# A change to a kernel

A Trainium2 kernel in raw Bass for eight cores. Each change is traced through the code before it is run; then its result is given, and at the end why.

## The inputs

From the reference program:

~~~python
kernel_name = 'mk_sandwich_d1_jaxref_1024_ee0b01'
def setup_inputs(seed: int = 0):
    np.random.seed(seed)
    _w = jnp.asarray
    def _L0_attn_setup():
        import jax, jax.numpy as jnp
        import numpy as np
        DIM = 1024
        def _circ_conv(x, key):
            D = x.shape[-1]
            return jnp.fft.irfft(jnp.fft.rfft(x, axis=-1) * jnp.fft.rfft(key), n=D, axis=-1)
        def _circ_corr(x, key):
            D = x.shape[-1]
            return jnp.fft.irfft(jnp.fft.rfft(x, axis=-1) * jnp.conj(jnp.fft.rfft(key)), n=D, axis=-1)
        key = jax.random.key(seed)
        k0, k1, k2 = jax.random.split(key, 3)
        B, T, D = (4, 2048, DIM)
        x = jax.random.normal(k0, (B, T, D), dtype=jnp.float32)
        bind_key = jax.random.normal(k1, (D,), dtype=jnp.float32) * 0.02
        unbind_key = jax.random.normal(k2, (D,), dtype=jnp.float32) * 0.02
        gate = jnp.ones((1,), dtype=jnp.float32)
        decay = jnp.asarray(0.9, dtype=jnp.float32)
        return {'x': x, 'bind_key': bind_key, 'unbind_key': unbind_key, 'gate': gate, 'decay': decay}
    _L0_attn_in = _L0_attn_setup()
    def _L0_ffn_setup():
        import jax, jax.numpy as jnp
        import numpy as np
        DIM = 1024
        HIDDEN = 3072
        SCALE = 1.0 / 127.0
        def _dequant(w_int, dtype):
            return w_int.astype(dtype) * jnp.asarray(SCALE, dtype)
        key = jax.random.key(seed)
        k_x, k_g, k_u, k_d = jax.random.split(key, 4)
        x = jax.random.normal(k_x, (4, 2048, DIM), dtype=jnp.float32)
        w_gate = jax.random.randint(k_g, (HIDDEN, DIM), -127, 128, dtype=jnp.int32)
        w_up = jax.random.randint(k_u, (HIDDEN, DIM), -127, 128, dtype=jnp.int32)
        w_down = jax.random.randint(k_d, (DIM, HIDDEN), -127, 128, dtype=jnp.int32)
        return {'x': x, 'w_gate': w_gate, 'w_up': w_up, 'w_down': w_down}
    _L0_ffn_in = _L0_ffn_setup()
    _d = {
        "L0_attn_x": _L0_attn_in["x"],
        "L0_attn_bind_key": _L0_attn_in["bind_key"],
        "L0_attn_unbind_key": _L0_attn_in["unbind_key"],
        "L0_attn_gate": _L0_attn_in["gate"],
        "L0_attn_decay": _L0_attn_in["decay"],
        "L0_ffn_w_gate": _L0_ffn_in["w_gate"],
        "L0_ffn_w_up": _L0_ffn_in["w_up"],
        "L0_ffn_w_down": _L0_ffn_in["w_down"],
    }
    _x0 = _d["L0_attn_x"]
    _d["L0_attn_x"] = jax.random.normal(jax.random.fold_in(jax.random.key(seed), 1), (8, 2048, 1024), dtype=_x0.dtype)
    del _x0
    return _d
~~~

## The kernel

This version passes the check below. Lines that stand in the diff are not repeated here, as marked.

~~~python
import numpy as np
from contextlib import ExitStack
import concourse.bass as bass
import concourse.mybir as mybir
from concourse.bass_utils import run_bass_kernel_spmd
F32 = mybir.dt.float32
F16 = mybir.dt.float16
BF16 = mybir.dt.bfloat16
I32 = mybir.dt.int32
AF = mybir.ActivationFunctionType
ALU = mybir.AluOpType
TN = 16
ND = 8
NH = 24
NSLOT = 3
EPS = 1e-5
INV_D = 1.0 / 1024.0
INV127 = 1.0 / 127.0
class Prog:
    def __init__(self, nc, es):
        self.nc, self.es = nc, es
        self.q = {k: [] for k in ("tensor", "vector", "scalar", "gpsimd", "sync")}
        self.sem, self.val, self.seen = {}, {}, {}
        for k in ("tensor", "vector", "scalar", "gpsimd"):
            self.new_sem(k)
    def new_sem(self, name):
        self.sem[name] = self.es.enter_context(self.nc.semaphore("s_" + name))
        self.val[name] = 0
    def wait(self, eng, *toks):
        for tok in toks:
            if tok is None:
                continue
            if isinstance(tok, list):
                self.wait(eng, *tok)
                continue
            name, v = tok
            if self.seen.get((eng, name), 0) >= v:
                continue
            self.seen[(eng, name)] = v
            self.q[eng].append(lambda e, s=self.sem[name], v=v: e.wait_ge(s, v))
    def put(self, eng, fn, *toks, sig=True):
        self.wait(eng, *toks)
        if not sig:
            self.q[eng].append(fn)
            return None
        self.val[eng] += 1
        self.q[eng].append(lambda e, f=fn, s=self.sem[eng]: f(e).then_inc(s, 1))
        return (eng, self.val[eng])
    def dma(self, eng, out, in_, name, *toks):
        if name not in self.sem:
            self.new_sem(name)
        self.wait(eng, *toks)
        self.val[name] += 16
        self.q[eng].append(lambda e, o=out, i=in_, s=self.sem[name]: e.dma_start(out=o, in_=i).then_inc(s, 16))
        return (name, self.val[name])
# ... lines 56 to 64 stand in the diff
    wdt = nc.dram_tensor("wdt", [128, NH * 1024], I32, kind="ExternalInput")
    out = nc.dram_tensor("out", [TN, 128, 1024], F32, kind="ExternalOutput")
    es = ExitStack()
    P = Prog(nc, es)
    top = [16512]
    def at(name, cols, dt, nbytes, off=None):
        if off is None:
            off = top[0]
            top[0] += (nbytes + 31) // 32 * 32
        return nc.alloc_sbuf_tensor_at(name, [128, cols], dt, offset=off), off
    X = [at(f"x{t}", 1024, F32, 4096)[0] for t in range(TN)]
    X2T, _ = at("x2t", 8192, BF16, 16384)
    H, HOFF = [], []
    for e in range(NH):
        h, o = at(f"h{e}", 1024, BF16, 2048)
        H.append(h)
        HOFF.append(o)
    WD, _ = at("wd", NH * 1024, BF16, NH * 2048)
    WGU, WOFF = [], []
    for i in range(NSLOT):
        wt, o = at(f"wgu{i}", 2048, BF16, 4096)
        WGU.append(wt)
        WOFF.append(o)
    V = [at(f"v{i}", 1024, F32, 4096)[0] for i in range(2)]
    X2S, _ = at("x2s", 1024, BF16, 2048)
    SIL = [at(f"sil{i}", 512, BF16, 1024)[0] for i in range(2)]
    G, _ = at("g", 1408, BF16, 2816)
    PW, _ = at("pw", 512, F32, 2048)
    L, _ = at("l", 512, F16, 1024)
    IDN, _ = at("idn", 128, BF16, 256)
    STA, _ = at("sta", 12 * 8, F32, 48 * 8)
# ... lines 96 to 111 stand in the diff
    X2S1, _ = at("x2s1", 1024, BF16, 2048, HOFF[4])
    ps = lambda n, cols, dt: es.enter_context(nc.psum_tensor(n, [128, cols], dt))
# ... lines 114 to 148 stand in the diff
    sq = [None] * TN
    lna = [None] * TN
    x1 = [None] * TN
    c2 = [None] * TN
    sqx = [None] * TN
    ln2 = [None] * TN
# ... lines 155 to 202 stand in the diff
            off = (512 * fc - 128 * a) % 1024
# ... lines 204 to 210 stand in the diff
            retr[t], ln1[t], x1[t - 2] if t >= 2 else None)
# ... lines 212 to 240 stand in the diff
            lna[t], sq[t])
# ... lines 242 to 254 stand in the diff
        old = (x2t[t - 2] if t >= 2 else None) if t < 8 else (x2t[t - 1] if t > 8 else sqx[15])
        x2[t] = P.put("scalar", lambda e: e.activation(
            x2_buf(t)[:], X[t][:], AF.Identity, bias=NB3[:, t:t + 1], scale=R3[:, t:t + 1]), ln2[t], old)
    def x2t_mm(t):
        for d in range(ND):
            x2t[t] = P.put("tensor", lambda e, d=d: e.transpose(
                PT[:, 128 * d:128 * d + 128], x2_buf(t)[:, 128 * d:128 * d + 128], IDN[:]),
                x2[t], ld_idn, free["pt"], sig=(d == ND - 1))
    def evt_op(t, eng, *toks):
        dst = X2T[:].rearrange("p (d t) -> p d t", d=ND)[:, :, 128 * (t % 8):128 * (t % 8) + 128]
        src = PT[:].rearrange("p (d t) -> p d t", d=ND)
        if eng == "scalar":
            evt[t] = P.put("scalar", lambda e: e.activation(dst, src, AF.Identity, bias=0.0, scale=1.0), x2t[t], *toks)
        else:
            evt[t] = P.put("vector", lambda e: e.tensor_copy(dst, src), x2t[t], *toks)
        free["pt"] = evt[t]
    wload = [None] * NH
# ... lines 272 to 279 stand in the diff
    SR = [(PA, 0, "pa0"), (PA, 1, "pa1"), (PS, 0, "ps")]
    def sbank(i):
# ... lines 282 to 359 stand in the diff
                yield e, c
# ... lines 361 to 416 stand in the diff
    def down(hf, tl):
        t = 8 * hf + tl
        pair, keys = dnp[tl % 3]
        c = tl // 4
        ends = []
        for fc in range(2):
            for e in range(NH):
                tok = P.put("tensor", lambda e_, fc=fc, e=e: e_.matmul(
                    pair[:, 512 * fc:512 * fc + 512], H[e][:, 128 * tl:128 * tl + 128],
                    WD[:, 1024 * e + 512 * fc:1024 * e + 512 * fc + 512], start=(e == 0), stop=(e == NH - 1)),
                    ht[(hf, e, c)], wd_tok[e // 4], [free[k] for k in keys], sig=(e == NH - 1))
            ends.append(tok)
            if hf == 0 and fc == 0:
                x2t_mm(8 + tl)
                evt_op(8 + tl, "scalar", dn_start)
        dn_end[(hf, tl)] = ends[1]
        P.put("vector", lambda e: e.bn_stats(STA[:, 12 * (t % 8):12 * (t % 8) + 6], pair[:, 0:512]), ends[0], sig=False)
# ... lines 434 to 462 stand in the diff
        down(1, tl)
    P.wait("sync", store)
    with nc.Block() as block:
        @block.sync
        def _(e):
            for f in P.q["sync"]:
                f(e)
        @block.gpsimd
        def _(e):
            for f in P.q["gpsimd"]:
                f(e)
        @block.vector
        def _(e):
            for f in P.q["vector"]:
                f(e)
        @block.scalar
        def _(e):
            for f in P.q["scalar"]:
                f(e)
        @block.tensor
        def _(e):
            for f in P.q["tensor"]:
                f(e)
    es.close()
    return nc
def kernel(L0_attn_x, L0_attn_bind_key, L0_attn_unbind_key, L0_attn_gate, L0_attn_decay,
           L0_ffn_w_gate, L0_ffn_w_up, L0_ffn_w_down):
    x = np.ascontiguousarray(np.asarray(L0_attn_x), dtype=np.float32)
    b = np.asarray(L0_attn_bind_key)
    u = np.asarray(L0_attn_unbind_key)
    gate = np.asarray(L0_attn_gate).reshape(1)
    decay = np.asarray(L0_attn_decay).reshape(())
    wg = np.asarray(L0_ffn_w_gate)
# ... lines 496 to 506 stand in the diff
    wgt = wg.reshape(NH, 128, ND, 128).transpose(0, 3, 2, 1).reshape(NH, 128, 1024)
    wut = wu.reshape(NH, 128, ND, 128).transpose(0, 3, 2, 1).reshape(NH, 128, 1024)
    wgu_h = np.ascontiguousarray(np.concatenate([wgt, wut], axis=2))
    wdt = np.ascontiguousarray(wd.T.reshape(NH, 128, 1024).transpose(1, 0, 2).reshape(128, NH * 1024))
    nc = build_nc()
# ... lines 512 to 518 stand in the diff
    return np.stack([res.results[c]["out"].reshape(2048, 1024) for c in range(8)], axis=0)
~~~

## The check

Each version is built for the chip and then run in the instruction-level simulator with its race detector on. The run must end, and the outputs must be finite and agree with the reference within bounds. A version can fail by a data race, a semaphore race, a deadlock, NaN or inf, wrong values, a read of memory that it has not written, or a refusal by the build. The simulator fills memory that was never written with NaN and refuses most reads of bytes that still belong to an earlier tile. The race detector takes semaphore waits and drains, with what follows from them, as order. Queue order serves between TensorE's matmuls and transposes, except in the row-tile case below; on another engine it does not order a compute instruction's write after an earlier compute instruction's read, whatever the distance. It also counts as data races, when nothing orders them, two engines on one PSUM bank and 32-partition quadrant, reads included; two matmuls from different row tiles of one tiling mode into one bank and quadrant; and two Pool instructions in which different Q7 cores both read or both write the same 16 partitions, the cores being counted from each operand's start partition. A wait on an engine's compute instruction covers its earlier compute instructions. Most reads of SBUF or PSUM bytes last written under another tensor's name are refused, padding included.

## Change 1, to the kernel above

~~~diff
--- before.py
+++ after.py
@@ -56,9 +56,9 @@
 def build_nc():
     nc = bass.Bass("TRN2", target_bir_lowering=False)
     xin = nc.dram_tensor("xin", [TN, 128, 1024], F32, kind="ExternalInput")
-    hbi = nc.dram_tensor("hbi", [128, 1920], F32, kind="ExternalInput")
-    hui = nc.dram_tensor("hui", [128, 1024], F32, kind="ExternalInput")
-    csti = nc.dram_tensor("csti", [128, 1536], F16, kind="ExternalInput")
+    hki = nc.dram_tensor("hki", [128, 789], F32, kind="ExternalInput")
+    csti = nc.dram_tensor("csti", [128, 640], F16, kind="ExternalInput")
+    cspi = nc.dram_tensor("cspi", [128, 512], F16, kind="ExternalInput")
     idni = nc.dram_tensor("idni", [128, 128], BF16, kind="ExternalInput")
     scai = nc.dram_tensor("scai", [128, 2], F32, kind="ExternalInput")
     wgu = nc.dram_tensor("wgu", [NH, 128, 2048], I32, kind="ExternalInput")
@@ -96,16 +96,17 @@
     MV, _ = at("mv", 2 * TN, F32, 8 * TN)
     col = lambda n, w=TN: at(n, w, F32, 4 * w)[0]
     SCA, SIG, LND, S8 = col("sca", 2), col("sig", 1), col("lnd", 1), col("s8", 8)
-    NHF, Z = col("nhf", 1), col("z", 1)
-    R1, NMX, NB1 = col("r1"), col("nmx"), col("nb1")
-    SV, SQV, R2, C2 = col("sv"), col("sqv"), col("r2"), col("c2")
+    Z, NHF = col("z", 1), col("nhf", 1)
+    R1, NB1, NB1S, NMXS = col("r1"), col("nb1"), col("nb1s"), col("nmxs")
+    SV, SQV, R2, NC2 = col("sv"), col("sqv"), col("r2"), col("nc2")
     SX, SQX, R3, NB3 = col("sx"), col("sqx"), col("r3"), col("nb3")
-    TA, TB, TC = col("ta"), col("tb"), col("tc")
+    MA, TA, MB, TB, GF = col("ma"), col("ta"), col("mb"), col("tb"), col("gf")
     assert top[0] <= 229368, top[0]
     LF, _ = at("lf", 512, F32, 2048, HOFF[0])
-    CST, _ = at("cst", 1536, F16, 3072, HOFF[1])
-    HB, _ = at("hb", 1920, BF16, 3840, WOFF[1])
-    HU, _ = at("hu", 1024, BF16, 2048, WOFF[2])
+    CST, _ = at("cst", 640, F16, 1280, HOFF[1])
+    CSP, _ = at("csp", 512, F16, 1024, HOFF[2])
+    HK, _ = at("hk", 789, BF16, 1578, HOFF[3])
+    WARM, _ = at("warm", 512, BF16, 1024, HOFF[5])
     XH = [[at(f"xh{c}_{i}", 1024, F16, 2048, HOFF[b + i])[0] for i in range(4)] for c, b in enumerate((20, 12, 20, 20))]
     ZT = [at(f"zt{c}", 4096, BF16, 8192, HOFF[b])[0] for c, b in enumerate((16, 8, 16, 16))]
     JNK = [at(f"jnk{i}", 1024, BF16, 2048, HOFF[6 + i])[0] for i in range(2)]
@@ -114,35 +115,44 @@
     PA, PB, PC = ps("pa", 1024, F32), ps("pb", 1024, F32), ps("pc", 1024, F32)
     PS = ps("psc", 512, F32)
     PT = ps("pt", 1024, BF16)
+    ld_hk = P.dma("gpsimd", HK[:], hki[:, :], "hk")
+    ld_sca = P.dma("scalar", SCA[:], scai[:, :], "sca")
     ld_cst = P.dma("scalar", CST[:], csti[:, :], "cst")
-    ld_sca = P.dma("scalar", SCA[:], scai[:, :], "sca")
     ld_idn = P.dma("scalar", IDN[:], idni[:, :], "idn")
-    ld_hu = P.dma("gpsimd", HU[:], hui[:, :], "hu")
-    ld_hb = P.dma("gpsimd", HB[:], hbi[:, :], "hb")
-    ld_x = [P.dma("sync", X[t][:], xin[t, :, :], f"x{t}") for t in range(TN)]
+    ld_csp = P.dma("scalar", CSP[:], cspi[:, :], "csp")
+    ld_x = []
+    for t in range(TN):
+        ld_x.append(P.dma("sync", X[t][:], xin[t, :, :], f"x{t}", ld_x[t - 3] if t >= 3 else None))
+    ms_w = P.put("vector", lambda e: e.memset(WARM[:], 0.0))
     ms_nh = P.put("gpsimd", lambda e: e.memset(NHF[:], -0.5))
     ms_z = P.put("vector", lambda e: e.memset(Z[:], 0.0))
+    free = {n: None for n in ("pa0", "pa1", "pb0", "pb1", "pc", "ps", "pt")}
+    def warm(n):
+        for i in range(n):
+            free["pb0"] = P.put("tensor", lambda e: e.matmul(
+                PB[:, 0:512], WARM[:, 0:128], WARM[:], start=True, stop=True), ms_w, sig=(i == n - 1))
     t = P.put("scalar", lambda e: e.activation(SIG[:], SCA[:, 0:1], AF.Sigmoid, bias=Z[:], scale=1.0), ld_sca, ms_z)
     t = P.put("vector", lambda e: e.tensor_scalar(SIG[:], SIG[:], 1e-18, None, ALU.max), t)
     t = P.put("scalar", lambda e: e.activation(LND[:], SIG[:], AF.Ln, bias=Z[:], scale=1.0), t)
-    t = P.put("scalar", lambda e: e.activation(LF[:], CST[:, 0:512], AF.Exp, bias=Z[:], scale=LND[:]), t, ld_cst)
-    tk_pw = P.put("scalar", lambda e: e.activation(PW[:], CST[:, 512:1024], AF.Exp, bias=Z[:], scale=LND[:]))
-    tk_l = P.put("vector", lambda e: e.tensor_tensor(L[:], LF[:], CST[:, 1024:1536], ALU.mult), t)
-    t = None
+    tk_lf = P.put("scalar", lambda e: e.activation(LF[:], CST[:, 0:512], AF.Exp, bias=Z[:], scale=LND[:]), t, ld_cst)
+    warm(10)
     for fc in range(2):
         for a in range(ND):
-            t = P.put("tensor", lambda e, fc=fc, a=a: e.matmul(
-                PC[:, 512 * fc:512 * fc + 512], HU[:, 128 * a:128 * a + 128],
-                HB[:, 128 * a + 512 * fc:128 * a + 512 * fc + 512], start=(a == 0), stop=(a == ND - 1)),
-                ld_hu, ld_hb, sig=(a == ND - 1))
-    pe_g = t
+            pe_g = P.put("tensor", lambda e, fc=fc, a=a: e.matmul(
+                PC[:, 512 * fc:512 * fc + 512], HK[:, 135 * fc + a:135 * fc + a + 128],
+                HK[:, 270 + a:270 + a + 512], start=(a == 0), stop=(a == ND - 1)),
+                ld_hk, sig=(a == ND - 1))
+    warm(10)
     P.put("scalar", lambda e: e.activation(G[:, 0:1024], PC[:], AF.Identity, bias=0.0, scale=SCA[:, 1:2]), pe_g)
     tk_g = P.put("scalar", lambda e: e.activation(G[:, 1024:1408], PC[:, 0:384], AF.Identity, bias=0.0, scale=SCA[:, 1:2]))
+    free["pc"] = tk_g
     st = [None] * TN
     ln1 = [None] * TN
+    ln1s = [None] * TN
     xh = [None] * TN
     scan = [[None] * ND for _ in range(4)]
     zt = [[None] * ND for _ in range(4)]
+    zt0 = None
     s8 = [None] * 4
     retr = [None] * TN
     vv = [None] * TN
@@ -155,48 +165,73 @@
     x2 = [None] * TN
     x2t = [None] * TN
     evt = [None] * TN
-    free = {n: None for n in ("pa0", "pa1", "pb0", "pb1", "pc", "ps", "pt")}
-    free["pc"] = tk_g
     def ln_stats(t):
         P.put("vector", lambda e: e.bn_stats(STA[:, 12 * (t % 8):12 * (t % 8) + 6], X[t][:, 0:512]), ld_x[t], sig=False)
         a = P.put("vector", lambda e: e.bn_stats(STA[:, 12 * (t % 8) + 6:12 * (t % 8) + 12], X[t][:, 512:1024]))
         st[t] = P.put("vector", lambda e: e.bn_aggr(MV[:, 2 * t:2 * t + 2], STA[:, 12 * (t % 8):12 * (t % 8) + 12]), a)
-    def power(dst, src, *toks):
-        return P.put("gpsimd", lambda e: e.tensor_tensor(dst, src, NHF[:], ALU.pow), *toks)
     def ts(dst, src, s1, s2, op0, op1, *toks):
         return P.put("gpsimd", lambda e: e.tensor_scalar(dst, src, s1, s2, op0, op1), *toks)
+    def rpow(dst, src, s1, op0, *toks):
+        return P.put("gpsimd", lambda e: e.scalar_tensor_tensor(dst, src, s1, NHF[:], op0, ALU.pow), ms_nh, *toks)
     def ln1_small(t):
         c = slice(t, t + 1)
-        a = ts(TA[:, c], MV[:, 2 * t + 1:2 * t + 2], EPS, 1.0, ALU.add, ALU.mult, st[t])
-        b = ts(NMX[:, c], MV[:, 2 * t:2 * t + 1], -1.0, 1.0, ALU.mult, ALU.mult)
-        a = power(R1[:, c], TA[:, c], a, ms_nh)
-        ln1[t] = ts(NB1[:, c], NMX[:, c], R1[:, c], 1.0, ALU.mult, ALU.mult, a, b)
-    def xhat(t):
+        a = rpow(R1[:, c], MV[:, 2 * t + 1:2 * t + 2], EPS, ALU.add, st[t])
+        ln1[t] = ts(NB1[:, c], MV[:, 2 * t:2 * t + 1], R1[:, c], -1.0, ALU.mult, ALU.mult, a)
+    def ln1_shift(t):
+        c = slice(t, t + 1)
+        ts(NMXS[:, c], MV[:, 2 * t:2 * t + 1], -1.0 / 32, 1.0, ALU.mult, ALU.mult)
+        ln1s[t] = ts(NB1S[:, c], NB1[:, c], 1.0 / 32, 1.0, ALU.mult, ALU.mult, ln1[t])
+    def xhat(t, eng="gpsimd"):
         ch, i = t // 4, t % 4
         old = scan[0][ND - 1] if ch == 2 else (scan[2][ND - 1] if ch == 3 else None)
-        xh[t] = P.put("gpsimd", lambda e: e.tensor_scalar(
-            XH[ch][i][:], X[t][:], R1[:, t:t + 1], NB1[:, t:t + 1], ALU.mult, ALU.add), ln1[t], old)
+        if eng == "scalar":
+            xh[t] = P.put("scalar", lambda e: e.activation(
+                XH[ch][i][:], X[t][:], AF.Identity, bias=NB1[:, t:t + 1], scale=R1[:, t:t + 1]), ln1[t], old)
+        else:
+            xh[t] = P.put("gpsimd", lambda e: e.tensor_scalar(
+                XH[ch][i][:], X[t][:], R1[:, t:t + 1], NB1[:, t:t + 1], ALU.mult, ALU.add), ln1[t], old)
     def scan_mm(ch, d, bank, key):
         for sg in range(4):
             scan[ch][d] = P.put("tensor", lambda e, sg=sg: e.matmul(
                 bank[:, 128 * sg:512], XH[ch][sg][:, 128 * d:128 * d + 128], L[:, 0:512 - 128 * sg],
                 start=(sg == 0), stop=(sg == 3), skip_group_check=True),
                 tk_l, xh[4 * ch + sg], free[key], sig=(sg == 3))
-    def scan_ev(ch, d, bank, key, eng="vector"):
+    def scan_ev(ch, d, bank, key):
         dst = ZT[ch][:, 512 * d:512 * d + 512]
         old = retr[3] if ch == 2 else (retr[11] if ch == 3 else None)
-        if ch == 0 and eng == "scalar":
-            zt[ch][d] = P.put("scalar", lambda e: e.activation(dst, bank[:], AF.Identity, bias=0.0, scale=1.0), scan[ch][d])
-        elif ch == 0:
-            zt[ch][d] = P.put("vector", lambda e: e.tensor_copy(dst, bank[:]), scan[ch][d])
-        else:
-            zt[ch][d] = P.put("vector", lambda e: e.scalar_tensor_tensor(
-                dst, PW[:], S8[:, d:d + 1], bank[:], ALU.mult, ALU.add), scan[ch][d], tk_pw, s8[ch - 1], old)
+        zt[ch][d] = P.put("vector", lambda e: e.scalar_tensor_tensor(
+            dst, PW[:], S8[:, d:d + 1], bank[:], ALU.mult, ALU.add), scan[ch][d], tk_pw, s8[ch - 1], old)
         free[key] = zt[ch][d]
         if d == ND - 1 and ch < 3:
-            s8[ch] = P.put("vector", lambda e: e.tensor_copy(
-                S8[:].rearrange("p (d o) -> p d o", o=1),
-                ZT[ch][:].rearrange("p (d t) -> p d t", d=ND)[:, :, 511:512]), zt[ch])
+            s8_op(ch, zt[ch])
+    def s8_op(ch, toks):
+        s8[ch] = P.put("vector", lambda e: e.tensor_copy(
+            S8[:].rearrange("p (d o) -> p d o", o=1),
+            ZT[ch][:].rearrange("p (d t) -> p d t", d=ND)[:, :, 511:512]), toks)
+    def scan_first():
+        for d in range(ND):
+            tok = P.put("tensor", lambda e, d=d: e.matmul(
+                PA[:, 128 * d:128 * d + 128], XH[0][0][:, 128 * d:128 * d + 128], L[:, 0:128],
+                start=True, stop=True), tk_l, xh[0], sig=(d == ND - 1))
+        z = P.put("scalar", lambda e: e.activation(
+            ZT[0][:].rearrange("p (d t) -> p d t", d=ND)[:, :, 0:128], PA[:].rearrange("p (d t) -> p d t", d=ND),
+            AF.Identity, bias=0.0, scale=1.0), tok)
+        free["pa0"] = free["pa1"] = z
+        return z
+    def scan_next(d, bank, key, eng):
+        for sg in range(4):
+            lo, off = (0, 128) if sg == 0 else (128 * sg - 128, 0)
+            tok = P.put("tensor", lambda e, sg=sg, lo=lo, off=off: e.matmul(
+                bank[:, lo:384], XH[0][sg][:, 128 * d:128 * d + 128], L[:, off:off + 384 - lo],
+                start=(sg == 0), stop=(sg == 3), skip_group_check=True),
+                tk_l, xh[sg], free[key], sig=(sg == 3))
+        scan[0][d] = tok
+        dst = ZT[0][:, 512 * d + 128:512 * d + 512]
+        if eng == "scalar":
+            zt[0][d] = P.put("scalar", lambda e: e.activation(dst, bank[:, 0:384], AF.Identity, bias=0.0, scale=1.0), tok)
+        else:
+            zt[0][d] = P.put("vector", lambda e: e.tensor_copy(dst, bank[:, 0:384]), tok)
+        free[key] = zt[0][d]
     def retr_mm(t, fc, pair, keys):
         ch, i = t // 4, t % 4
         for a in range(ND):
@@ -204,7 +239,7 @@
             retr[t] = P.put("tensor", lambda e, a=a, off=off: e.matmul(
                 pair[:, 512 * fc:512 * fc + 512], ZT[ch][:, 512 * a + 128 * i:512 * a + 128 * i + 128],
                 G[:, off:off + 512], start=(a == 0), stop=(a == ND - 1)),
-                zt[ch][a], tk_g, [free[k] for k in keys], sig=(a == ND - 1))
+                zt0 if t == 0 else zt[ch][a], tk_g, [free[k] for k in keys], sig=(a == ND - 1))
     def v_op(t, pair, keys):
         vv[t] = P.put("vector", lambda e: e.scalar_tensor_tensor(
             V[t % 2][:], X[t][:], R1[:, t:t + 1], pair[:], ALU.mult, ALU.add, accum_out=SV[:, t:t + 1]),
@@ -212,29 +247,21 @@
         for k in keys:
             free[k] = vv[t]
     jtok = [None, None, None]
+    jseq = []
     def junk(t):
         i = len(jseq) % 2 if t < 8 else 2
         jseq.append(i)
         return i, (JNK[i] if i < 2 else X2S)
-    jseq = []
     def sq_op(t):
         i, jnk = junk(t)
         jtok[i] = sq[t] = P.put("scalar", lambda e: e.activation(
-            jnk[:], V[t % 2][:], AF.Square, bias=NB1[:, t:t + 1], scale=1.0, accum_out=SQV[:, t:t + 1]),
-            vv[t], x2t[6] if t >= 8 else None, jtok[i])
-    def rstd_small(t, s, s2, shift, rdst, *toks):
+            jnk[:], V[t % 2][:], AF.Square, bias=NB1S[:, t:t + 1], scale=1.0 / 32, accum_out=SQV[:, t:t + 1]),
+            vv[t], ln1s[t], x2t[6] if t >= 8 else None, jtok[i])
+    def lna_small(t):
         c = slice(t, t + 1)
-        a = ts(TA[:, c], s[:, c], INV_D, shift[:, c], ALU.mult, ALU.add, *toks)
-        b = ts(TB[:, c], TA[:, c], TA[:, c], -1.0, ALU.mult, ALU.mult, a)
-        b = ts(TC[:, c], s2[:, c], INV_D, TB[:, c], ALU.mult, ALU.add, b)
-        b = ts(TC[:, c], TC[:, c], EPS, 1.0, ALU.add, ALU.mult, b)
-        return power(rdst[:, c], TC[:, c], b), a
-    def lna_small(t):
-        lna[t], _ = rstd_small(t, SV, SQV, NB1, R2, sq[t], vv[t])
-    def c2_small(t):
-        c = slice(t, t + 1)
-        a = ts(TB[:, c], SV[:, c], -INV_D, 1.0, ALU.mult, ALU.mult, lna[t])
-        c2[t] = ts(C2[:, c], TB[:, c], R2[:, c], 1.0, ALU.mult, ALU.mult, a)
+        a = ts(MA[:, c], SV[:, c], INV_D, NB1[:, c], ALU.mult, ALU.add, vv[t])
+        a = ts(TA[:, c], MA[:, c], MA[:, c], EPS, ALU.mult, ALU.subtract, a)
+        lna[t] = rpow(R2[:, c], SQV[:, c], TA[:, c], ALU.subtract, a, sq[t])
     def x1_op(t):
         x1[t] = P.put("vector", lambda e: e.scalar_tensor_tensor(
             X[t][:], V[t % 2][:], R2[:, t:t + 1], X[t][:], ALU.mult, ALU.add, accum_out=SX[:, t:t + 1]),
@@ -242,13 +269,14 @@
     def sqx_op(t):
         i, jnk = junk(t)
         jtok[i] = sqx[t] = P.put("scalar", lambda e: e.activation(
-            jnk[:], X[t][:], AF.Square, bias=NMX[:, t:t + 1], scale=1.0, accum_out=SQX[:, t:t + 1]), x1[t], jtok[i])
+            jnk[:], X[t][:], AF.Square, bias=NMXS[:, t:t + 1], scale=1.0 / 32, accum_out=SQX[:, t:t + 1]), x1[t], jtok[i])
     def ln2_small(t):
         c = slice(t, t + 1)
-        r, _ = rstd_small(t, SX, SQX, NMX, R3, sqx[t], c2[t])
-        r = ts(R3[:, c], R3[:, c], INV127, 1.0, ALU.mult, ALU.mult, r)
-        a = ts(TB[:, c], SX[:, c], -INV_D, 1.0, ALU.mult, ALU.mult)
-        ln2[t] = ts(NB3[:, c], TB[:, c], R3[:, c], 1.0, ALU.mult, ALU.mult, r, a)
+        c2[t] = ts(NC2[:, c], SV[:, c], INV_D, R2[:, c], ALU.mult, ALU.mult, lna[t])
+        a = ts(MB[:, c], SX[:, c], INV_D, MV[:, 2 * t:2 * t + 1], ALU.mult, ALU.subtract, x1[t])
+        a = ts(TB[:, c], MB[:, c], MB[:, c], EPS, ALU.mult, ALU.subtract, a)
+        a = rpow(R3[:, c], SQX[:, c], TB[:, c], ALU.subtract, a, sqx[t])
+        ln2[t] = ts(NB3[:, c], SX[:, c], -INV_D, R3[:, c], ALU.mult, ALU.mult, a)
     def x2_buf(t):
         return X2S1 if (t < 8 and t % 2 == 1) else X2S
     def x2_op(t):
@@ -272,8 +300,7 @@
     upend = {}
     def load_w(hf, e):
         i = (hf * NH + e) % NSLOT
-        old = upend.get(hf * NH + e - NSLOT, pe_g)
-        wload[e] = P.dma("gpsimd", WGU[i][:], wgu[e, :, :], f"wg{i}", old)
+        wload[e] = P.dma("gpsimd", WGU[i][:], wgu[e, :, :], f"wg{i}", upend.get(hf * NH + e - NSLOT))
     wd_tok = []
     def load_wd(i):
         wd_tok.append(P.dma("gpsimd", WD[:, 4096 * i:4096 * i + 4096], wdt[:, 4096 * i:4096 * i + 4096], f"wd{i}"))
@@ -282,78 +309,99 @@
         ten, h, key = SR[i % 3]
         return ten[:, 512 * h:512 * h + 512], key
     RP = [(PC, ["pc"]), (PB, ["pb0", "pb1"])]
+    ln_stats(0)
+    ln1_small(0)
+    xhat(0)
+    ln_stats(1)
+    tk_l = P.put("vector", lambda e: e.tensor_tensor(L[:, 0:128], LF[:, 0:128], CST[:, 512:640], ALU.mult), tk_lf)
+    tk_l = P.put("vector", lambda e: e.tensor_copy(L[:, 128:512], LF[:, 128:512]))
+    ln1_small(1)
+    xhat(1, "scalar")
+    scan_first_done = scan_first()
+    zt0 = scan_first_done
+    ln_stats(2)
+    ln1_small(2)
+    xhat(2)
+    ln_stats(3)
+    ln1_small(3)
+    xhat(3, "scalar")
+    tk_pw = P.put("scalar", lambda e: e.activation(PW[:], CSP[:], AF.Exp, bias=Z[:], scale=LND[:]), ld_csp)
+    for fc in range(2):
+        retr_mm(0, fc, *RP[0])
     for t in range(4):
+        ln1_shift(t)
+    ln_stats(4)
+    ln1_small(4)
+    xhat(4)
+    ln_stats(5)
+    ln1_small(5)
+    xhat(5)
+    v_op(0, *RP[0])
+    for d in range(ND):
+        b, key = sbank(d)
+        scan_next(d, b, key, "vector" if d % 2 else "scalar")
+        if d == 2:
+            sq_op(0)
+            lna_small(0)
+    s8_op(0, zt[0])
+    x1_op(0)
+    ln1_shift(4)
+    ln1_shift(5)
+    sqx_op(0)
+    ln2_small(0)
+    for t in (6, 7):
         ln_stats(t)
         ln1_small(t)
         xhat(t)
-    for d in range(ND):
-        b, k = sbank(d)
-        scan_mm(0, d, b, k)
-        scan_ev(0, d, b, k, "scalar" if d % 2 == 0 else "vector")
-    for t in (4, 5):
-        ln_stats(t)
-        ln1_small(t)
-        xhat(t)
-    def step(k):
-        if 1 <= k:
-            sqx_op(k - 1)
-            ln2_small(k - 1)
+        ln1_shift(t)
+    for k in range(1, 8):
+        for fc in range(2):
+            retr_mm(k, fc, *RP[k % 2])
+        if k >= 2:
+            x2t_mm(k - 2)
         v_op(k, *RP[k % 2])
         sq_op(k)
         lna_small(k)
-        if k >= 1:
-            x2_op(k - 1)
-    for k in range(8):
-        for fc in range(2):
-            retr_mm(k, fc, *RP[k % 2])
-        step(k)
+        x2_op(k - 1)
         if k >= 2:
-            x2t_mm(k - 2)
-            evt_op(k - 2, "scalar")
-        if k < 2:
-            ln_stats(6 + k)
-            ln1_small(6 + k)
-            xhat(6 + k)
-        x1_op(k)
-        c2_small(k)
-        if k == 2:
-            for d in range(ND):
-                b, key = sbank(ND + d)
+            evt_op(k - 2, "vector")
+        if k in (2, 3):
+            for d in range(4 * k - 8, 4 * k - 4):
+                b, key = sbank(d)
                 scan_mm(1, d, b, key)
                 scan_ev(1, d, b, key)
+        x1_op(k)
+        sqx_op(k)
+        ln2_small(k)
         if k == 3:
             for e in range(NSLOT):
                 load_w(0, e)
         if k >= 4:
             ln_stats(4 + k)
             ln1_small(4 + k)
+            ln1_shift(4 + k)
             xhat(4 + k)
     silt = [None, None]
     ht = {}
-    def slot(hf, n, e, c):
+    dn_end = {}
+    def products(hf, n, e, c, half):
         s = (hf * NH + e) % NSLOT
         ten, k0, k1 = ((PA, "pa0", "pa1"), (PB, "pb0", "pb1"))[(n + hf) % 2]
         ev = [evt[8 * hf + 4 * c + i] for i in range(4)]
-        for half, key in ((0, k0), (1, k1)):
-            for d in range(ND):
-                tok = P.put("tensor", lambda e_, d=d, half=half: e_.matmul(
-                    ten[:, 512 * half:512 * half + 512], WGU[s][:, 1024 * half + 128 * d:1024 * half + 128 * d + 128],
-                    X2T[:, 1024 * d + 512 * c:1024 * d + 512 * c + 512], start=(d == 0), stop=(d == ND - 1)),
-                    wload[e], ev, free[key], sig=(d == ND - 1))
-            if half == 0:
-                tg = tok
-        tu = tok
-        upend[hf * NH + e] = tu
-        sil = SIL[n % 2]
-        tsil = P.put("scalar", lambda e_: e_.activation(sil[:], ten[:, 0:512], AF.Silu, bias=Z[:], scale=1.0), tg, silt[n % 2])
-        free[k0] = tsil
-        th = P.put("vector", lambda e_: e_.scalar_tensor_tensor(
-            H[e][:, 512 * c:512 * c + 512], sil[:], INV127, ten[:, 512:1024], ALU.mult, ALU.mult),
-            tsil, tu, dn_end.get((hf - 1, 4 * c + 3)))
-        silt[n % 2] = th
-        free[k1] = th
-        ht[(hf, e, c)] = th
-    dn_end = {}
+        for d in range(ND):
+            tok = P.put("tensor", lambda e_, d=d: e_.matmul(
+                ten[:, 512 * half:512 * half + 512], WGU[s][:, 1024 * half + 128 * d:1024 * half + 128 * d + 128],
+                X2T[:, 1024 * d + 512 * c:1024 * d + 512 * c + 512], start=(d == 0), stop=(d == ND - 1)),
+                wload[e], ev, free[(k0, k1)[half]], sig=(d == ND - 1))
+        if half == 0:
+            silt[n % 2] = P.put("scalar", lambda e_: e_.activation(
+                SIL[n % 2][:], ten[:, 0:512], AF.Silu, bias=Z[:], scale=INV127), tok, silt[n % 2])
+            free[k0] = silt[n % 2]
+        else:
+            upend[hf * NH + e] = tok
+            ht[(hf, e, c)] = silt[n % 2] = free[k1] = P.put("vector", lambda e_: e_.scalar_tensor_tensor(
+                H[e][:, 512 * c:512 * c + 512], SIL[n % 2][:], INV127 * INV127, ten[:, 512:1024], ALU.mult, ALU.mult),
+                silt[n % 2], tok, dn_end.get((hf - 1, 4 * c + 3)))
     def order():
         for c in range(2):
             for e in range(NSLOT):
@@ -361,56 +409,47 @@
         for e in range(NSLOT, NH):
             for c in range(2):
                 yield e, c
-    items = {}
-    n = 3
+    work = {}
+    def put_at(n, half, fn):
+        work.setdefault((n, half), []).append(fn)
+    SB = [(PC[:, 0:512], "pc"), (PC[:, 512:1024], "pc1"), (PS[:], "ps")]
+    free["pc1"] = free["pc"]
+    def scan_item(ch, d):
+        b, key = SB[d % 3]
+        scan_mm(ch, d, b, key)
+        scan_ev(ch, d, b, key)
+    def retr_item(t, fc):
+        retr_mm(t, fc, PC, ["pc", "pc1"])
+        if fc == 1:
+            v_op(t, PC, ["pc", "pc1"])
+            sq_op(t)
+            lna_small(t)
+    put_at(0, 1, lambda: (x2t_mm(6), evt_op(6, "vector")))
+    put_at(2, 0, lambda: (x2t_mm(7), evt_op(7, "vector")))
+    n = 4
     for ch in (2, 3):
-        for d in range(0, ND, 2):
-            items[n] = [("s", ch, d), ("s", ch, d + 1)]
-            n += 1
+        for d in range(ND):
+            put_at(n + d // 2, d % 2, lambda ch=ch, d=d: scan_item(ch, d))
+        n += 4
         for t in range(4 * ch, 4 * ch + 4):
-            items[n] = [("r", t, 0)]
-            items[n + 1] = [("r", t, 1)]
+            put_at(n, 1, lambda t=t: retr_item(t, 0))
+            put_at(n + 1, 1, lambda t=t: retr_item(t, 1))
+            put_at(n + 2, 1, lambda t=t: x1_op(t))
+            put_at(n + 3, 0, lambda t=t: (sqx_op(t), ln2_small(t)))
             n += 2
-    later = {}
-    def at_slot(m, fn):
-        later.setdefault(m, []).append(fn)
     for t in range(12, 16):
-        m = 4 + 2 * (t - 12)
-        at_slot(m, lambda t=t: ln_stats(t))
-        at_slot(m, lambda t=t: ln1_small(t))
-        at_slot(max(m, 9), lambda t=t: xhat(t))
-    sqx_op(7)
-    ln2_small(7)
+        put_at(9 + 2 * (t - 12), 0, lambda t=t: (ln_stats(t), ln1_small(t), ln1_shift(t), xhat(t)))
     x2_op(7)
     for n, (e, c) in enumerate(order()):
-        slot(0, n, e, c)
-        if c == 1 and e + NSLOT < NH:
-            load_w(0, e + NSLOT)
-        if e in (3, 6, 9, 12, 15, 18) and c == 1:
-            load_wd(len(wd_tok))
-        for fn in later.pop(n, []):
-            fn()
-        if n == 0:
-            x2t_mm(6)
-            evt_op(6, "scalar")
-        if n == 2:
-            x2t_mm(7)
-            evt_op(7, "scalar")
-        for it in items.get(n, []):
-            if it[0] == "s":
-                _, ch, d = it
-                scan_mm(ch, d, PS[:], "ps")
-                scan_ev(ch, d, PS[:], "ps")
-            else:
-                _, t, fc = it
-                retr_mm(t, fc, PC, ["pc"])
-                if fc == 1:
-                    v_op(t, PC, ["pc"])
-                    sq_op(t)
-                    lna_small(t)
-                    at_slot(n + 1, lambda t=t: (x1_op(t), c2_small(t)))
-                    at_slot(n + 2, lambda t=t: (sqx_op(t), ln2_small(t)))
-    dnp = [(PC, ["pc"]), (PA, ["pa0", "pa1"]), (PB, ["pb0", "pb1"])]
+        for half in range(2):
+            products(0, n, e, c, half)
+            if half == 1 and c == 1 and e + NSLOT < NH:
+                load_w(0, e + NSLOT)
+            if half == 1 and e in (3, 6, 9, 12, 15, 18) and c == 1:
+                load_wd(len(wd_tok))
+            for fn in work.pop((n, half), []):
+                fn()
+    dnp = [(PC, ["pc", "pc1"]), (PA, ["pa0", "pa1"]), (PB, ["pb0", "pb1"])]
     fin = [None] * TN
     obuf = [None, None]
     store = []
@@ -434,29 +473,29 @@
         a = P.put("vector", lambda e: e.bn_stats(STA[:, 12 * (t % 8) + 6:12 * (t % 8) + 12], pair[:, 512:1024]), ends[1])
         a = P.put("vector", lambda e: e.bn_aggr(MV[:, 2 * t:2 * t + 2], STA[:, 12 * (t % 8):12 * (t % 8) + 12]), a)
         s = slice(t, t + 1)
-        b = ts(TA[:, s], MV[:, 2 * t + 1:2 * t + 2], EPS, 1.0, ALU.add, ALU.mult, a)
-        b = power(R1[:, s], TA[:, s], b)
-        g = ts(TB[:, s], MV[:, 2 * t:2 * t + 1], R1[:, s], -1.0, ALU.mult, ALU.mult, b)
-        g = ts(NB1[:, s], TB[:, s], C2[:, s], 1.0, ALU.add, ALU.mult, g, c2[t])
+        b = rpow(R1[:, s], MV[:, 2 * t + 1:2 * t + 2], EPS, ALU.add, a)
+        g = ts(GF[:, s], MV[:, 2 * t:2 * t + 1], R1[:, s], NC2[:, s], ALU.mult, ALU.add, b, c2[t])
         o = V[tl % 2]
-        y = P.put("scalar", lambda e: e.activation(o[:], pair[:], AF.Identity, bias=NB1[:, s], scale=R1[:, s]), g, obuf[tl % 2])
+        for lo, hi in (((0, 512), (512, 1024)) if t == TN - 1 else ((0, 1024),)):
+            y = P.put("scalar", lambda e, lo=lo, hi=hi: e.activation(
+                o[:, lo:hi], pair[:, lo:hi], AF.Identity, bias=0.0, scale=R1[:, s]), b, obuf[tl % 2])
+            fin[t] = P.put("vector", lambda e, lo=lo, hi=hi: e.scalar_tensor_tensor(
+                X[t][:, lo:hi], o[:, lo:hi], GF[:, s], X[t][:, lo:hi], ALU.subtract, ALU.add), y, g)
+            store.append(P.dma("sync", out[t, :, lo:hi], X[t][:, lo:hi], f"st{t}", fin[t]))
         for k in keys:
             free[k] = y
-        fin[t] = P.put("vector", lambda e: e.tensor_tensor(X[t][:], X[t][:], o[:], ALU.add), y)
         obuf[tl % 2] = fin[t]
-        store.append(P.dma("sync", out[t, :, :], X[t][:], f"st{t}", fin[t]))
     dn_start = upend[NH - 1]
     x2_op(8)
     for tl in range(8):
-        if tl < 7:
-            pass
         down(0, tl)
         if tl < 7:
             x2_op(9 + tl)
         if tl < NSLOT:
             load_w(1, tl)
     for n, (e, c) in enumerate(order()):
-        slot(1, n, e, c)
+        for half in range(2):
+            products(1, n, e, c, half)
         if c == 1 and e + NSLOT < NH:
             load_w(1, e + NSLOT)
     for tl in range(8):
@@ -496,11 +535,13 @@
     wu = np.asarray(L0_ffn_w_up)
     wd = np.asarray(L0_ffn_w_down)
     q = np.arange(128)[:, None]
-    hbi = np.ascontiguousarray(b[(q + np.arange(1920)[None, :]) % 1024])
-    hui = np.ascontiguousarray(u[(q + np.arange(1024)[None, :]) % 1024])
+    n = np.arange(135)[None, :]
+    hki = np.ascontiguousarray(np.concatenate(
+        [u[(8 * q + n) % 1024], u[(8 * q + n + 512) % 1024], b[(8 * q + np.arange(519)[None, :]) % 1024]], axis=1))
     jj = np.arange(512)[None, :]
     csti = np.ascontiguousarray(np.concatenate(
-        [np.maximum(jj - q, 0), np.broadcast_to(jj + 1, (128, 512)), jj >= q], axis=1).astype(np.float16))
+        [np.maximum(jj - q, 0), jj[:, :128] >= q], axis=1).astype(np.float16))
+    cspi = np.ascontiguousarray(np.broadcast_to(jj + 1, (128, 512)).astype(np.float16))
     idni = np.eye(128, dtype=np.float32).astype(mybir.dt.np(BF16))
     scai = np.ascontiguousarray(np.concatenate(
         [np.broadcast_to(decay, (128, 1)), np.broadcast_to(gate, (128, 1))], axis=1).astype(np.float32))
@@ -512,7 +553,7 @@
     in_maps = []
     for c in range(8):
         in_maps.append(dict(
-            xin=x[c].reshape(TN, 128, 1024), hbi=hbi, hui=hui, csti=csti, idni=idni, scai=scai,
+            xin=x[c].reshape(TN, 128, 1024), hki=hki, csti=csti, cspi=cspi, idni=idni, scai=scai,
             wgu=wgu_h, wdt=wdt,
         ))
     res = run_bass_kernel_spmd(nc, in_maps, core_ids=list(range(8)))
~~~

### Trace

1. The diff in order.
   - Inputs: `hbi` and `hui` become `hki` [128,789]; `csti` shrinks to 640 and `cspi` [128,512] is new.
   - Small columns: NB1S, NMXS, NC2, MA, MB and GF are added; NMX, C2 and TC go.
   - Overlays: CST at HOFF[1], CSP at HOFF[2], HK at HOFF[3], WARM at HOFF[5].
   - Loads: `ld_x` is chained by three, `warm` writes PB bank 0, and the G matmuls read HK.
   - Norms: `rpow` runs on Pool, and the squares are scaled by 1/32.
   - Scan: chunk 0 splits into `scan_first` and `scan_next`; `retr_mm(0)` waits on `zt0`.
   - FFN: `slot` becomes `products`, `work` replaces `items` and `later`, and PC gains a second key `pc1`.
   - Tail: `y` has zero bias, `fin` subtracts GF, and tile 15 is stored in two halves.

2. Space, in bytes: 16512 + X 65536 + X2T 16384 + H 49152 + WD 49152 + WGU 12288 + V 8192 = 217216. Adding X2S 2048, SIL 2048, G 2816, PW 2048, L 1024, IDN 256, STA 384 and MV 128 gives 227968. SCA, SIG, LND, S8, Z and NHF take 192, and seventeen columns of 64 take 1088: 229248. The assert allows 229368, so it fits.

3. HK arithmetic. The widths are 135+135+519 = 789. The last slices end at 135+7+128 = 270 and 270+7+512 = 789. With m = 8q+a, the sum is u[m+p+512fc]·b[m+j]. Its lag is j-p-512fc, equal to j-p+512fc mod 1024, as in the old form. The f32-to-bf16 cast is issued from gpsimd, which the DMA rules require. CST and CSP need no cast.

4. Do the overlays get overwritten early? H[0] is written by vector after a tensor product that waits `evt[0..3]`, vector tokens later than `tk_l`; this closes LF and CST. CSP and CST are also read by scalar, and H writes wait for Silu. HK, WARM and X2S1 are read by tensor, and H writes wait for `tok`. ZT[3] is last read at n=27, while H[16] is written from n=32. XH[3] is last read at n=19, while H[20] comes at n=40.

5. L: columns 128 to 511 satisfy j >= q always, so copying LF there is exact. The second vector token covers the first. CST's load reaches vector through `tk_lf`, because scalar waited `ld_cst`.

6. `scan_first`: eight groups of 128 columns go into PA's two banks, each start and stop. A later start clears bits but not data, so the finished groups survive. `z` reads PA after `tok` and frees both keys. `scan_next`: sg=0 uses L[128:512] over 0:384, sg=1 L[0:384], sg=2 L[0:256] at 128, sg=3 L[0:128] at 256. These are the old products shifted by 128. `retr_mm(0)` reads only columns 0:128 of each block, all covered by `zt0`. `s8_op(0, zt[0])` waits on every entry, scalar ones included.

7. Norm algebra. SQV is the mean square of v+NB1; TA = mean² - EPS; `SQV - TA` to the -0.5 power matches. For X, SQX, MB and TB follow the same form, and NB3 = -SX/D·R3. The dropped INV127 in R3 returns as Silu's scale and as `INV127 * INV127`. Finally (o - GF) + X with GF = mean·R1 + NC2 equals the old result. NB1S and NMXS are covered on scalar by `ln1s[t]`, which every tile sets before its `sq_op`: `ln1_shift(15)` is at n=15 and `sq_op(15)` at n=27.

8. Operands of `rpow`: Pool, SBUF, [128,1] fp32, one scalar that is an immediate or a column. It never touches PSUM. The Trainium skill does not say whether this form with `pow` is refused on Pool; the earlier code already used tensor `pow` there.

9. The loop over k. At k=1 `x2_op(0)` has `ln2[0]`. At k=3 `x2_op(2)` waits `x2t[0]`, set at k=2. At k=7 `x2t[5]` is set, which the following `x2_op(7)` needs. Scan chunk 1 finishes at k=3, before `retr_mm(4)`. Every token is made before its use, so no cycle arises.

10. Banks in the FFN phase. `free["pc1"] = free["pc"]` is vv[6]. Scan items at n=4..7 use pc, pc1 and ps; retrieval waits for both PC keys and `v_op` sets both. `dnp` carries both keys too. PA and PB alternate by n, with Silu on k0 and the vector product on k1. evt[7] comes at n=2 half 0, ahead of c=1 at n=3. `sqx[15]` is at n=29, before `x2_op(8)`.

11. In `down`, `y` reads the pair after `b`, which waits for `bn_aggr` and thus both vector reads. V[0]'s first reuse is behind x1_op(14) through the same vector token. `fin` waits for `y` and `g`, and later use of V waits for `obuf`.

12. The store. For t = 15 the loop runs (0,512) and (512,1024), each with `store.append(P.dma("sync", ..., f"st{t}", fin[t]))`. Both DMAs use semaphore st15: tokens ("st15",16) and ("st15",32). Is the second DMA ordered after the first's completion? Its only token is the second `fin`, a vector instruction, which depends on scalar `y` and `g` and not on st15. Both can therefore be in flight. The output bytes are disjoint, so no data race follows.

13. `P.wait("sync", store)` takes the tokens in list order. For st15, `seen` is 0, so `wait_ge(s, 16)` is emitted, then `wait_ge(s, 32)`. Sixteen DMA engines post increments independently, and the Trainium skill's page on DMA warns that two DMAs in flight on one semaphore let a wait for the first be met by the second's early completions. The wait for 16 is exactly that; one queue gives no completion order. The wait for 32 makes the final state sound but leaves the 16 wait ambiguous.

14. Do other semaphores repeat this? wg0..2 are reused only after `upend`, whose matmul waited for the earlier load. x{t}, wd{i}, hk, csp and the other st names are used once. Only st15 is shared in flight.

15. Weighing: values, space, banks and overlays hold. The one fault is the ambiguous `wait_ge` of 16 on st15, present on every schedule because no instruction orders the two increments. What remains uncertain is whether the detector accepts it, given the following wait for 32. The forecast is a semaphore race.

Verdict before the run: it fails with a semaphore race (chance of passing: 36 in 100).

### Result

The version was refused by the build.

~~~text
ValueError: I-239: Engine Pool is invalid for TensorScalarPtr instruction. Must be DVE. A scalar_tensor_tensor runs only on the Vector engine (DVE), and the compiler refuses the program. Use nc.vector.scalar_tensor_tensor
  line 509, in build_nc: @block.gpsimd
  line 512, in _: f(e)
  line 47, in <lambda>: self.q[eng].append(lambda e, f=fn, s=self.sem[eng]: f(e).then_inc(s, 1))
  line 175, in <lambda>: return P.put("gpsimd", lambda e: e.scalar_tensor_tensor(dst, src, s1, NHF[:], op0, ALU.pow), ms_nh, *toks)
~~~

## Trying a fix

The message rejects the instruction `rpow` puts on Pool: `scalar_tensor_tensor` runs only on the Vector engine. Change 1 introduced that helper. Line 175 is its body, line 47 issues it through `put`, and lines 509 and 512 replay the Pool queue. All four printed uses of `rpow` (R1 twice, R2, R3) share the body, so one edit covers them. A repair can compute (src op0 s1) to the power -0.5 with Pool forms the passing kernel used: `tensor_scalar` into dst, then, after its token, `tensor_tensor` with `NHF` and `pow`. The norms stay on Pool and need no new column. A separate fault waits behind the refusal, found in step 13: both halves of tile 15 count on st15, and the final wait for 16 can be met by increments of either. Each piece therefore gets its own semaphore.

~~~diff
--- before.py
+++ after.py
@@ -173,5 +173,6 @@
         return P.put("gpsimd", lambda e: e.tensor_scalar(dst, src, s1, s2, op0, op1), *toks)
     def rpow(dst, src, s1, op0, *toks):
-        return P.put("gpsimd", lambda e: e.scalar_tensor_tensor(dst, src, s1, NHF[:], op0, ALU.pow), ms_nh, *toks)
+        a = ts(dst, src, s1, 1.0, op0, ALU.mult, *toks)
+        return P.put("gpsimd", lambda e: e.tensor_tensor(dst, dst, NHF[:], ALU.pow), ms_nh, a)
     def ln1_small(t):
         c = slice(t, t + 1)
@@ -482,5 +483,5 @@
             fin[t] = P.put("vector", lambda e, lo=lo, hi=hi: e.scalar_tensor_tensor(
                 X[t][:, lo:hi], o[:, lo:hi], GF[:, s], X[t][:, lo:hi], ALU.subtract, ALU.add), y, g)
-            store.append(P.dma("sync", out[t, :, lo:hi], X[t][:, lo:hi], f"st{t}", fin[t]))
+            store.append(P.dma("sync", out[t, :, lo:hi], X[t][:, lo:hi], f"st{t}_{lo}", fin[t]))
         for k in keys:
             free[k] = y
~~~

Both Pool forms were in the passing kernel, and the token of `ts` orders the in-place power after its input is written. Readers wait for the power itself. SBUF stays at 229248 bytes; one semaphore is added. Every store wait now counts a single DMA. What remains is a hidden fault in the rewritten scan, bank or overlay schedule, or a Pool refusal of `subtract`; the recounted waits make a pass likely. Chance of passing: 82 in 100.

The patched version passed the check.

The run confirms that the build accepts the split `rpow` and that the patched version meets the whole check; it was not run on a chip. The patch cures the fault. It gives up only the fusion: each call is again two Pool instructions. The two stores of tile 15 stay free to overlap. No run tested the `st{t}_{lo}` line alone, so its need rests on the argument. Making the second store wait for the first would also serve.

## Why change 1 failed

An instruction must be one that its engine accepts, whatever ALU operations it carries; the builder applies this rule when the Pool queue is replayed, after the space assert has held and before any wait can be simulated. Before the change, `ts(...)` and `power` kept the two steps apart on Pool, and every `scalar_tensor_tensor` call stood on `"vector"`.

For the stores, an increment that a wait did not count is safe only when it is ordered after the wait or after the increments counted. Neither held for the second store of tile 15. Before the change each tile had one store and its own semaphore. The refusal came first, so no run shows a report on this point.

On a chip. The build refuses this version, so no program exists and nothing reaches a chip.

The trace in hindsight. Step 8 reached the right line and went past it. It left open whether the form is refused on Pool, then rested on "the earlier code already used tensor `pow` there". That supports the `pow` operation and `tensor_tensor`, not the instruction `scalar_tensor_tensor`. A list of instructions per engine would have shown the risk: the earlier kernel has Pool `tensor_scalar`, `tensor_tensor` and `memset`, while `v_op`, `x1_op`, `scan_ev` and the H product put `scalar_tensor_tensor` on vector. Step 15 then dropped the doubt from its list of uncertainties and called the wait on `st15` "The one fault", which is false.

The forecast rested on steps 12 and 13, two DMAs sharing `st15`. Those lines are as described, and the hazard matches the Trainium skill's page "DMA: Bandwidth & Descriptors". Step 10 also left out the scan items at n=16..19.

To carry over. When a change fuses two Pool instructions into one, check that the new instruction itself is accepted on that engine; the earlier use of its ALU operation there is not enough, and `scalar_tensor_tensor` is refused on Pool.
